# A tail of TensorE matmuls with varied operand shapes and strides, appended after the last batch of the cross-attention kernel

A Trainium2 kernel in Tile, reviewed for correctness before it was run.

## The reference

~~~python
import numpy as np
import jax
import jax.numpy as jnp
def _softmax(x, axis=-1):
    return jax.nn.softmax(x, axis=axis)
def _gelu(x):
    return jax.nn.gelu(x, approximate=True)
def _silu(x):
    return jax.nn.silu(x)
def _sigmoid(x):
    return jax.nn.sigmoid(x)
def _layernorm(x, axis=-1, eps=1e-05):
    m = jnp.mean(x, axis=axis, keepdims=True)
    v = jnp.var(x, axis=axis, keepdims=True)
    return (x - m) / jnp.sqrt(v + eps)
def _scatter_add(tgt, idx, src, axis=0):
    return tgt.at[idx].add(src)
def _segment_sum(src, seg, n):
    return jax.ops.segment_sum(src, seg, n)
kernel_name = 'mk_xattn_seq_d1_seqx_r2_879c67'
def setup_inputs(seed: int=0):
    np.random.seed(seed)
    _w = jnp.asarray
    def _rec_inputs():
        import jax
        import jax.numpy as jnp
        _rk = jax.random.key(seed)
        x = 7.22e-05 + 1 * jax.random.normal(jax.random.fold_in(_rk, 1), (32, 256, 1024), jnp.float32)
        _lenS = 256 - jax.random.randint(jax.random.fold_in(_rk, 7), (32,), 0, max(1, 256 // 4) + 1, jnp.int32)
        _lenS2 = 256 - jax.random.randint(jax.random.fold_in(_rk, 8), (32,), 0, max(1, 256 // 4) + 1, jnp.int32)
        _ctx_2048P = jax.random.normal(jax.random.fold_in(_rk, 11), (32, 16, 1024), jnp.float32)
        _ctx_2048c = jax.random.dirichlet(jax.random.fold_in(_rk, 511), 0.3 * jnp.ones((16,), jnp.float32), (32, 256))
        _ctx_2048t = jnp.einsum('bsk,bkd->bsd', _ctx_2048c, _ctx_2048P)
        _ctx_2048t = _ctx_2048t * jax.lax.rsqrt(jnp.mean(jnp.square(_ctx_2048t)) + 1e-12) * 0.953939
        ctx_2048 = 4.13588e-05 + 0.999923 * (_ctx_2048t + 0.3 * jax.random.normal(jax.random.fold_in(_rk, 611), (32, 256, 1024), jnp.float32))
        return (x, ctx_2048)
    x, ctx_2048 = _rec_inputs()
    def _L0_xattn_setup():
        import jax, jax.numpy as jnp
        import numpy as np
        B, C, N = (8, 256, 1024)
        key = jax.random.key(seed)
        ks = jax.random.split(key, 7)
        s = 1.0 / np.sqrt(C)
        return {'x': jax.random.normal(ks[0], (B, C, N), dtype=jnp.float32), 'y': jax.random.normal(ks[1], (B, C, N), dtype=jnp.float32), 'w_qk': jax.random.normal(ks[2], (C, C), dtype=jnp.float32) * s, 'w_v': jax.random.normal(ks[3], (C, C), dtype=jnp.float32) * s, 'b_v': jax.random.normal(ks[4], (C,), dtype=jnp.float32) * s, 'w_t': jax.random.normal(ks[5], (C, C), dtype=jnp.float32) * s, 'b_t': jax.random.normal(ks[6], (C,), dtype=jnp.float32) * s}
    _L0_xattn_all = _L0_xattn_setup()
    _L0_xattn_in = {k: v for k, v in _L0_xattn_all.items() if k in ('w_qk', 'w_v', 'b_v', 'w_t', 'b_t')}
    del _L0_xattn_all
    return {'x': x, 'ctx_2048': ctx_2048, 'L0_xattn_w_qk': _L0_xattn_in['w_qk'], 'L0_xattn_w_v': _L0_xattn_in['w_v'], 'L0_xattn_b_v': _L0_xattn_in['b_v'], 'L0_xattn_w_t': _L0_xattn_in['w_t'], 'L0_xattn_b_t': _L0_xattn_in['b_t']}
def reference(x, ctx_2048, L0_xattn_w_qk, L0_xattn_w_v, L0_xattn_b_v, L0_xattn_w_t, L0_xattn_b_t):
    import jax
    import jax.numpy as jnp
    def _L0_xattn_ref(x, y, w_qk, w_v, b_v, w_t, b_t):
        import jax, jax.numpy as jnp
        import numpy as np
        B, C, N = (8, 256, 1024)
        x_q = jnp.einsum('oc,bcn->bno', w_qk, y)
        x_k = jnp.einsum('oc,bcn->bon', w_qk, x)
        x_v = jnp.einsum('oc,bcn->bon', w_v, x) + b_v[None, :, None]
        energy = jnp.einsum('bnc,bcm->bnm', x_q, x_k)
        attention = jax.nn.softmax(energy, axis=-1)
        attention = attention / (1e-07 + attention.sum(axis=1, keepdims=True))
        x_r = jnp.einsum('bcn,bnm->bcm', x_v, attention)
        x_r = jax.nn.relu(jnp.einsum('oc,bcn->bon', w_t, x - x_r) + b_t[None, :, None])
        return x + x_r
    x = _L0_xattn_ref(x, ctx_2048, L0_xattn_w_qk, L0_xattn_w_v, L0_xattn_b_v, L0_xattn_w_t, L0_xattn_b_t)
    return x
_drawn_inputs = setup_inputs
def setup_inputs(seed=0):
    import zlib
    import numpy as np
    out = dict(_drawn_inputs(seed))
    spreads = {}
    factors = {}
    for name, (base, spread) in spreads.items():
        noise = np.random.default_rng([zlib.crc32(name.encode()), seed]).standard_normal(out[name].shape)
        drawn = base * np.exp(spread * noise) if base else spread * noise
        out[name] = jnp.asarray(drawn.astype(out[name].dtype))
    for name, factor in factors.items():
        out[name] = (out[name] * factor).astype(out[name].dtype)
    return out
~~~

## The kernel before

This version passed the check below.

~~~python
from contextlib import ExitStack, nullcontext
import concourse.bass as bass
import concourse.tile as tile
from concourse import mybir
from concourse.bass import ts
from concourse.masks import make_identity
from concourse._compat import with_exitstack
F32 = mybir.dt.float32
F32R = mybir.dt.float32r
AF = mybir.ActivationFunctionType
ALU = mybir.AluOpType
AX = mybir.AxisListType
@with_exitstack
def kernel_body(
    ctx: ExitStack,
    tc: tile.TileContext,
    x: bass.AP,
    y: bass.AP,
    w_qk: bass.AP,
    w_v: bass.AP,
    b_v: bass.AP,
    w_t: bass.AP,
    b_t: bass.AP,
    out: bass.AP,
):
    nc = tc.nc
    B, C, N = x.shape
    P = 128
    KC = C // P
    NT = N // P
    MB = 512
    MH = N // MB
    HT = NT // 2
    EPS = 1e-7
    G32 = 32
    NG = P // G32
    NB = N // G32
    UP = 4096.0
    FORMS = 3
    HIGH, LOW, REST = range(FORMS)
    ORDER = (HIGH, REST, LOW)
    const = ctx.enter_context(tc.tile_pool(name="const", bufs=1))
    ps_m = ctx.enter_context(tc.tile_pool(name="ps_m", bufs=1, space=bass.MemoryType.PSUM))
    one = ctx.enter_context(tc.tile_pool(name="one", bufs=1))
    yp = ctx.enter_context(tc.tile_pool(name="yp", bufs=3))
    ep = ctx.enter_context(tc.tile_pool(name="ep", bufs=3))
    rawp = ctx.enter_context(tc.tile_pool(name="rawp", bufs=4))
    sp = ctx.enter_context(tc.tile_pool(name="sp", bufs=4))
    class InOrder:
        def __init__(self, engine):
            self.engine = engine
            self.last = None
        def __getattr__(self, name):
            def call(*args, **kwargs):
                behind = nullcontext() if self.last is None else tc.issue_after(self.last.ins)
                with behind:
                    self.last = getattr(self.engine, name)(*args, **kwargs)
                return self.last
            return call
    pe, dve, act, pool = (InOrder(g) for g in (nc.tensor, nc.vector, nc.scalar, nc.gpsimd))
    load = nc.sync.dma_start
    banks = ps_m.tile([P, 8, MB], F32, name="banks")
    def pair(j):
        return banks[:, 2 * j : 2 * j + 2]
    def flat(p):
        return p.rearrange("p h m -> p (h m)")
    def value(v):
        return v.bitcast(F32)
    def accumulate(into, from_):
        return pool.dma_start(into, from_, accum_op=ALU.add)
    stage = one.tile([P, KC, N], F32, tag="z", name="stage")
    def two(j):
        return stage.rearrange("p k n -> p (k n)")[:, 2 * j * C : 2 * (j + 1) * C].rearrange(
            "p (k c) -> p k c", k=KC
        )
    wqk, wv, wt = two(0), two(1), two(2)
    ident = two(3)[:, 0, :P]
    bv = two(3)[:, 1, 0:KC].rearrange("p (k o) -> p k o", o=1)
    bt = two(3)[:, 1, KC : 2 * KC].rearrange("p (k o) -> p k o", o=1)
    for k, start in enumerate((load, act.dma_start)):
        start(wqk[:, k], w_qk[ts(k, P)])
    def raw(name):
        return rawp.tile([P, N], F32, tag="raw", name=name)
    def raw_x(name, b, k):
        to = raw(f"{name}_{b}_{k}")
        load(to, x[b, ts(k, P)])
        return to
    def y_half(b, half):
        return y[b].rearrange("(k p) n -> p k n", p=P)[:, :, ts(half, MB)]
    x0 = [raw_x("x", 0, k) for k in range(KC)]
    load(wt, w_t.rearrange("(k p) c -> p k c", p=P))
    load(bv, b_v.rearrange("(k p o) -> p k o", p=P, o=1))
    load(wv, w_v.rearrange("(k p) c -> p k c", p=P))
    load(bt, b_t.rearrange("(k p o) -> p k o", p=P, o=1))
    few = const.tile([P, P], F32, name="few")
    dve.memset(few, 0.0)
    parts = const.tile([P, NB, NG + 1], F32, name="parts")
    dve.memset(parts[:, :, NG], EPS)
    sc = const.tile([P, NB, 1], F32, name="sc")
    ubias = const.tile([P, KC, 1], F32, name="ubias")
    xbias = const.tile([P, KC, 1], F32, name="xbias")
    for _ in range(5):
        pe.matmul(banks[:, 7, :P], few, few, start=True, stop=True)
    make_identity(nc, ident)
    def weights(name, ps, by):
        to = const.tile([P, FORMS, KC, C], F32R, name=name)
        for k in range(KC):
            p = ps[k][:, :C]
            high, low, rest = (to[:, j, k] for j in range(FORMS))
            act.mul(high, p, by)
            d = sp.tile([P, C], F32, tag="wd", name=f"{name}d{k}")
            dve.scalar_tensor_tensor(d, p, by, value(high), ALU.mult, ALU.subtract)
            dve.tensor_scalar(low, d, UP, None, ALU.mult)
            dve.scalar_tensor_tensor(rest, p, by, value(low), ALU.mult, ALU.subtract)
        return to
    def soon(forms, from_):
        high, low, rest = forms
        act.copy(high, from_)
        dve.tensor_tensor(rest, from_, value(high), ALU.subtract)
        dve.scalar_tensor_tensor(low, value(high), 1.0 / UP, value(rest), ALU.mult, ALU.add)
    def matmul(into, lhs, rhs, start, stop):
        pe.matmul(into, lhs, rhs, start=start, stop=stop, skip_group_check=True)
    class Queries:
        def __init__(self, q):
            self.b, self.half = divmod(q, MH)
            self.from_ = raw(f"y_{self.b}_{self.half}").rearrange("p (k n) -> p k n", k=KC)
            load(self.from_, y_half(self.b, self.half))
        def high(self):
            self.f = yp.tile([P, FORMS, KC, MB], F32R, tag="yf", name=f"yf_{self.b}_{self.half}")
            act.copy(self.f[:, HIGH], self.from_)
        def minus(self):
            act.mul(self.f[:, REST], value(self.f[:, HIGH]), -1.0)
        def rest(self):
            accumulate(self.f[:, REST], y_half(self.b, self.half))
        def scaled(self):
            act.mul(self.f[:, LOW], value(self.f[:, HIGH]), 1.0 / UP)
        def low(self):
            accumulate(value(self.f[:, LOW]), value(self.f[:, REST]))
        def soon(self):
            self.f = yp.tile([P, FORMS, KC, MB], F32R, tag="yf", name=f"yf_{self.b}_{self.half}")
            soon([self.f[:, j] for j in range(FORMS)], self.from_)
    class Right:
        def __init__(self, p, forms):
            self.p = flat(p)
            self.forms = forms
        def high(self):
            act.mul(self.forms[0], self.p, 1.0 / UP)
        def low(self):
            dve.scalar_tensor_tensor(
                self.forms[1], value(self.forms[0]), -UP, self.p, ALU.mult, ALU.add
            )
        def rest(self):
            dve.scalar_tensor_tensor(
                self.forms[2], self.p, 1.0 / UP, value(self.forms[1]), ALU.mult, ALU.subtract
            )
    class Batch:
        def __init__(self, b):
            self.b = b
            self.at = b % 2
            self.row, self.ef, self.uf = {}, {}, []
        def load_x(self):
            self.xr = [raw_x("x", self.b, k) for k in range(KC)]
        def x_high(self, k):
            if k == 0:
                self.xf = one.tile([P, FORMS, KC, N], F32R, tag="xf", name=f"xf_{self.b}")
            act.copy(self.xf[:, HIGH, k], self.xr[k])
        def x_rest(self, k):
            pool.tensor_tensor(
                self.xf[:, REST, k], self.xr[k], value(self.xf[:, HIGH, k]), ALU.subtract
            )
        def x_scaled(self, k):
            act.mul(self.xf[:, LOW, k], value(self.xf[:, HIGH, k]), 1.0 / UP)
        def x_low(self, k):
            accumulate(value(self.xf[:, LOW, k]), value(self.xf[:, REST, k]))
        def channels(self, p, w, i):
            for h in range(MH):
                for j in ORDER:
                    for k in range(KC):
                        matmul(
                            p[:, h],
                            w[:, j, k, ts(i, P)],
                            self.xf[:, j, k, ts(h, MB)],
                            j == ORDER[0] and k == 0,
                            j == ORDER[-1] and k == KC - 1,
                        )
        def keys(self, i):
            if i == 0:
                self.gf = one.tile([P, FORMS, KC, N], F32R, tag="gf", name=f"gf_{self.b}")
            p = pair((self.at + i) % 2)
            self.channels(p, gw, i)
            return Right(p, [self.gf[:, j, i] for j in range(FORMS)])
        def values(self, q):
            p = pair(2 if q else 3 if self.b == 0 else self.at)
            for t in range(HT):
                for j in ORDER:
                    for k in range(KC):
                        matmul(
                            p[:, t // 2, ts(t % 2, C)],
                            self.xf[:, j, k, ts(q * HT + t, P)],
                            vw[:, j, k],
                            t % 2 == 0 and j == ORDER[0] and k == 0,
                            j == ORDER[-1] and k == KC - 1,
                        )
            u = one.tile([P, FORMS, HT * C], F32R, tag=f"uf{q}", name=f"uf_{self.b}_{q}")
            self.uf.append(u)
            return Right(p, [u[:, j] for j in range(FORMS)])
        def straight(self, c, to=3):
            self.channels(pair(to), tw, c)
            self.x_from = pair(to)
        def straight_out(self, c, halves=None):
            if not hasattr(self, "xe"):
                self.xe = one.tile([P, KC, N], F32, tag="xe", name=f"xe_{self.b}")
            at = slice(0, MH) if halves is None else halves
            act.activation(
                self.xe[:, c].rearrange("p (h m) -> p h m", h=MH)[:, at],
                self.x_from[:, at],
                AF.Identity,
                bias=xbias[:, c],
                scale=1.0,
            )
        def place(self, n):
            return pair((self.at + 1 + n) % 2)
        def energy(self, n):
            p = self.place(n)
            yf = ys[self.b * MH + n // HT].f
            for h in range(MH):
                for j in ORDER:
                    for k in range(KC):
                        matmul(
                            p[:, h],
                            yf[:, j, k, ts(n % HT, P)],
                            self.gf[:, j, k, ts(h, MB)],
                            j == ORDER[0] and k == 0,
                            j == ORDER[-1] and k == KC - 1,
                        )
        def lowest(self, n):
            low = sp.tile([P, 1], F32, tag="nm", name=f"nm_{self.b}_{n}")
            dve.tensor_reduce(low, flat(self.place(n)), AX.X, ALU.min)
            self.row[n] = low
        def exp(self, n):
            rs = sp.tile([P, 1], F32, tag="rs", name=f"rs_{self.b}_{n}")
            p = flat(self.place(n))
            act.activation(p, p, AF.Exp, bias=self.row[n], scale=-1.0, accum_out=rs)
            self.row[n] = rs
        def recip(self, n):
            ri = sp.tile([P, 1], F32, tag="ri", name=f"ri_{self.b}_{n}")
            dve.reciprocal(ri, self.row[n])
            self.row[n] = ri
        def high(self, n, h):
            if h == 0:
                self.ef[n] = ep.tile([P, FORMS, N], F32R, tag="ef", name=f"ef_{self.b}_{n}")
            act.mul(self.ef[n][:, HIGH, ts(h, MB)], self.place(n)[:, h], self.row[n])
        def rest(self, n, h):
            f = self.ef[n][:, :, ts(h, MB)]
            dve.scalar_tensor_tensor(
                f[:, REST], self.place(n)[:, h], self.row[n], value(f[:, HIGH]), ALU.mult, ALU.subtract
            )
        def scaled(self, n):
            act.mul(self.ef[n][:, LOW], value(self.ef[n][:, HIGH]), 1.0 / UP)
        def low(self, n):
            f = self.ef[n]
            pool.tensor_tensor(f[:, LOW], value(f[:, LOW]), value(f[:, REST]), ALU.add)
        def share(self, n):
            p, ri = self.place(n), self.row[n]
            if n == 0:
                self.acc = one.tile([P, N], F32, tag="acc", name=f"acc_{self.b}")
            for h in range(MH):
                a = self.acc[:, ts(h, MB)]
                if n == 0:
                    dve.tensor_scalar(a, p[:, h], ri, None, ALU.mult)
                else:
                    dve.scalar_tensor_tensor(a, p[:, h], ri, a, ALU.mult, ALU.add)
        def forms(self, n):
            for h in range(MH):
                self.high(n, h)
                self.rest(n, h)
            self.scaled(n)
            self.low(n)
        def attention(self, n):
            u = self.uf[n // HT][:, :, ts(n % HT, C)]
            for c in range(KC):
                for h in range(MH):
                    for j in ORDER:
                        matmul(
                            pair(2 + c)[:, h],
                            u[:, j, ts(c, P)],
                            self.ef[n][:, j, ts(h, MB)],
                            n == 0 and j == ORDER[0],
                            n == NT - 1 and j == ORDER[-1],
                        )
        def columns(self):
            dve.tensor_reduce(
                parts[:, :, 0],
                self.acc.rearrange("p (j r) -> p j r", r=G32),
                AX.X,
                ALU.add,
                apply_transpose=True,
            )
        def inverse(self):
            def moved(out_, in_):
                dve.tensor_reduce(out_, in_.unsqueeze(2), AX.X, ALU.add)
            s = sc[:, :, 0]
            for a in range(1, NG):
                moved(parts[:G32, :, a], parts[ts(a, G32), :, 0])
            dve.tensor_reduce(s[:G32], parts[:G32], AX.X, ALU.add)
            dve.reciprocal(s[:G32], s[:G32])
            moved(s[G32 : 2 * G32], s[:G32])
            moved(s[2 * G32 :], s[: 2 * G32])
            rc = one.tile([P, NB, G32], F32, tag="rc", name=f"rc_{self.b}")
            self.rc = rc.rearrange("p j r -> p (j r)")
            dve.transpose(self.rc, sc.to_broadcast([P, NB, G32]))
        def divided(self, c):
            if c == 0:
                self.z = one.tile([P, KC, N], F32, tag="z", name=f"z_{self.b}")
            dve.scalar_tensor_tensor(
                self.z[:, c], flat(pair(2 + c)), ubias[:, c], self.rc, ALU.add, ALU.mult
            )
        def joined(self, c):
            pool.tensor_tensor(self.z[:, c], self.z[:, c], self.xe[:, c], ALU.add)
        def relu(self, c):
            act.activation(self.z[:, c], self.z[:, c], AF.Relu)
        def load_out(self):
            self.xo = [raw_x("xo", self.b, c) for c in range(KC)]
        def put(self, c):
            pool.tensor_tensor(self.z[:, c], self.z[:, c], self.xo[c], ALU.add)
            load(out[self.b, ts(c, P)], self.z[:, c])
        def finish(self):
            z = one.tile([P, KC, N], F32, tag="z", name=f"z_{self.b}")
            for c in range(KC):
                for h in range(MH):
                    at = ts(h, MB)
                    zh, xh = z[:, c, at], self.xo[c][:, at]
                    dve.scalar_tensor_tensor(
                        zh, pair(2 + c)[:, h], ubias[:, c], self.rc[:, at], ALU.add, ALU.mult
                    )
                    dve.tensor_tensor(zh, zh, self.xe[:, c, at], ALU.add)
                    if h == 0:
                        act.activation(zh, zh, AF.Relu)
                        pool.tensor_tensor(zh, zh, xh, ALU.add)
                    else:
                        dve.scalar_tensor_tensor(zh, zh, 0.0, xh, ALU.max, ALU.add)
                    load(out[self.b, ts(c, P), at], zh)
    ys = {}
    cur = Batch(0)
    for q in range(3):
        ys[q] = Queries(q) if q < 2 else None
    pg = [banks[:, i] for i in range(KC)]
    for i in range(KC):
        for k in range(KC):
            pe.matmul(
                pg[i][:, :C], wqk[:, k, ts(i, P)], wqk[:, k, :], start=(k == 0), stop=(k == KC - 1)
            )
    cur.xf = one.tile([P, FORMS, KC, N], F32R, tag="xf", name="xf_0")
    xs = [[cur.xf[:, j, k] for j in range(FORMS)] for k in range(KC)]
    soon(xs[0], x0[0])
    gw = weights("gw", pg, -UP)
    soon(xs[1], x0[1])
    pt = [banks[:, 2 + i] for i in range(KC)]
    for i in range(KC):
        for k in range(KC):
            pe.transpose(pt[i][:, ts(k, P)], wt[:, k, ts(i, P)], ident)
    wtT = one.tile([P, N], F32, tag="acc", name="wtT")[:, : KC * C].rearrange(
        "p (k c) -> p k c", k=KC
    )
    for k in range(KC):
        act.copy(wtT[:, k], pt[k][:, :C])
    pw = [banks[:, 4 + i] for i in range(KC)]
    for i in range(KC):
        for k in range(KC):
            pe.matmul(
                pw[i][:, :C], wv[:, k, ts(i, P)], wtT[:, k, :], start=(k == 0), stop=(k == KC - 1)
            )
    pb = banks[:, 6]
    for i in range(KC):
        for k in range(KC):
            pe.matmul(
                pb[:, i : i + 1], wtT[:, k, ts(i, P)], bv[:, k], start=(k == 0), stop=(k == KC - 1)
            )
    tw = weights("tw", pt, 1.0)
    vw = weights("vw", pw, -UP)
    for k in range(KC):
        act.mul(ubias[:, k], pb[:, k : k + 1], EPS)
        dve.tensor_tensor(xbias[:, k], bt[:, k], pb[:, k : k + 1], ALU.subtract)
    k0 = cur.keys(0)
    k0.high()
    k0.low()
    k0.rest()
    k1 = cur.keys(1)
    ys[0].soon()
    k1.high()
    k1.low()
    k1.rest()
    ys[2] = Queries(2)
    for q in (1, 2):
        ys[q].high()
        ys[q].minus()
        ys[q].rest()
        ys[q].scaled()
    last = None
    for b in range(B):
        more = b + 1 < B
        nxt = Batch(b + 1)
        first = b == 0
        v0 = cur.values(0)
        v0.high()
        if first or not more:
            v0.low()
        if first:
            v1 = cur.values(1)
        cur.energy(0)
        cur.lowest(0)
        if first:
            v0.rest()
        else:
            if more:
                v0.low()
            v1 = cur.values(1)
        cur.exp(0)
        cur.recip(0)
        v1.high()
        if first:
            cur.energy(1)
            for q in (1, 2):
                ys[q].low()
        else:
            v0.rest()
        cur.forms(0)
        if first:
            v1.low()
            v1.rest()
        if more:
            cur.straight(0)
            cur.straight_out(0)
        if not first:
            last.relu(0)
            last.load_out()
            last.put(0)
        cur.share(0)
        if not first:
            v1.low()
            cur.energy(1)
        cur.lowest(1)
        if not first:
            v1.rest()
        cur.exp(1)
        cur.recip(1)
        if more:
            cur.straight(1)
            cur.straight_out(1, ts(0, 1))
        for h in range(MH):
            cur.high(1, h)
            cur.rest(1, h)
        if more:
            cur.straight_out(1, ts(1, 1))
        cur.scaled(1)
        cur.low(1)
        if more:
            nxt.load_x()
        cur.energy(2)
        cur.share(1)
        for n in range(2, NT):
            if n > 2:
                cur.energy(n)
            cur.lowest(n)
            if n > 2:
                cur.share(n - 1)
            cur.exp(n)
            cur.recip(n)
            cur.forms(n)
            cur.attention(n - 2)
            if more and n == 2:
                nxt.x_high(0)
                nxt.x_rest(0)
            elif more and n == 3:
                nxt.x_high(1)
                nxt.x_rest(1)
                nxt.x_scaled(0)
            elif more and n == 4:
                nxt.x_scaled(1)
                nxt.x_low(0)
                nxt.x_low(1)
            if last and n == 5:
                last.relu(1)
                last.put(1)
        if more:
            k0 = nxt.keys(0)
        else:
            cur.load_out()
            cur.straight(0, nxt.at)
            cur.straight_out(0)
        cur.share(NT - 1)
        if more:
            k0.high()
            k0.low()
            k0.rest()
        cur.columns()
        cur.inverse()
        cur.attention(NT - 2)
        later = [q for q in (2 * b + 3, 2 * b + 4) if q < B * MH]
        if more:
            k1 = nxt.keys(1)
        else:
            cur.straight(1, 1 - nxt.at)
            cur.straight_out(1)
        for q in later:
            ys[q] = Queries(q)
            ys[q].high()
            ys[q].minus()
            if more and q == later[0]:
                k1.high()
            ys[q].rest()
            ys[q].scaled()
        if more:
            k1.low()
            k1.rest()
        cur.attention(NT - 1)
        if more:
            for c in range(KC):
                cur.divided(c)
                cur.joined(c)
        else:
            cur.finish()
        for q in later:
            ys[q].low()
        last, cur = cur, nxt
_INS = [
    "x", "ctx_2048", "L0_xattn_w_qk", "L0_xattn_w_v", "L0_xattn_b_v", "L0_xattn_w_t", "L0_xattn_b_t",
]
_OUTS = [((32, 256, 1024), "float32")]
def kernel(**inputs):
    import numpy as _np
    import concourse.bacc as _bacc
    import concourse.tile as _tile
    from concourse import mybir as _mybir
    from concourse.bass_utils import run_bass_kernel_spmd as _run
    nc = _bacc.Bacc("TRN2", target_bir_lowering=False, num_devices=1)
    arrays, args = {}, []
    for name in _INS:
        a = _np.ascontiguousarray(inputs[name])
        arrays[f"in_{name}_dram"] = a
        args.append(nc.dram_tensor(f"in_{name}_dram", a.shape, _mybir.dt.from_np(a.dtype), kind="ExternalInput").ap())
    for i, (shape, dtype) in enumerate(_OUTS):
        dt = _mybir.dt.from_np(_np.dtype(dtype))
        args.append(nc.dram_tensor(f"out_{i}_dram", shape, dt, kind="ExternalOutput").ap())
    with _tile.TileContext(nc) as tc:
        kernel_body(tc, *args)
    r = _run(nc, [arrays], core_ids=[0])
    got = tuple(r.results[0][f"out_{i}_dram"] for i in range(len(_OUTS)))
    return got[0]
~~~

## The change

After the batch loop, the kernel runs short series of matmuls on data still in SBUF, so that a trace shows how TensorE's rate depends on operand form. The series vary the number of stationary columns, the stationary and moving strides, zero-step broadcasts, half the partitions, permuted moving patterns, a shorter moving operand, rotating banks and bf16. All results go to PSUM banks that the attention no longer needs, and nothing reads them. The 32 batches and their stores stay as they were.

~~~diff
--- before.py
+++ after.py
@@ -522,8 +522,38 @@
             cur.finish()
         for q in later:
             ys[q].low()
         last, cur = cur, nxt
+    BF = mybir.dt.bfloat16
+    def run(lhs, rhs, count=12, into=None):
+        into = banks[:, 7] if into is None else into
+        for i in range(count):
+            matmul(into, lhs, rhs, i == 0, i == count - 1)
+    wide = gw.rearrange("p j k c -> p (j k c)")
+    move = last.xf.rearrange("p j k n -> p (j k n)")
+    few16 = one.tile([P, 2 * N], BF, tag="acc", name="few16")
+    act.copy(few16[:, :N], value(move[:, :N]))
+    ones = wide[:, :P]
+    flow = move[:, :MB]
+    run(ones, flow, 40)
+    run(wide[:, :64], flow, into=banks[:64, 7])
+    run(wide[:, :32], flow, into=banks[:32, 7])
+    run(wide[:, : 2 * P : 2], flow)
+    run(wide[:, : 4 * P : 4], flow)
+    run(wide[:, : 8 * P : 8], flow)
+    run(ones, move[:, : 2 * MB : 2])
+    run(ones, move[:, : 4 * MB : 4])
+    run(ones, move[:, :1].to_broadcast([P, MB]))
+    run(wide[:, :1].to_broadcast([P, P]), flow)
+    run(wide[:64, :P], move[:64, :MB])
+    run(wide[64:, :P], move[64:, :MB])
+    run(ones, move[:, : 2 * MB].rearrange("p (b a) -> p a b", a=2)[:, :, : MB // 2])
+    run(ones, move[:, :MB].rearrange("p (b a) -> p a b", a=2))
+    run(ones, move[:, :MB].rearrange("p (b a) -> p a b", a=16))
+    run(ones, move[:, 0:384], into=banks[:, 7, :384])
+    for i in range(12):
+        matmul(banks[:, 4 + i % 4], ones, flow, True, True)
+    run(few16[:, :P], few16[:, :MB])
 _INS = [
     "x", "ctx_2048", "L0_xattn_w_qk", "L0_xattn_w_v", "L0_xattn_b_v", "L0_xattn_w_t", "L0_xattn_b_t",
 ]
 _OUTS = [((32, 256, 1024), "float32")]
~~~

## The check

The check is the build for the chip, then a run in the instruction-level simulator with its race detector on. The run must end, and the outputs must be finite and agree with the reference within bounds. The ways it can end:

A. it passes
B. a data race: two accesses to the same memory (SBUF, PSUM or DRAM) that nothing orders, a PSUM bank conflict among them
C. a semaphore race: a wait that different increments can meet, or an increment or clear that is not ordered with a wait and can change what the wait sees
D. deadlock or hang: instructions wait on each other for ever, whether the build finds the cycle, the simulator stops, or the run times out
E. NaN or inf turns up in an output or on the way
F. wrong values: finite, but they differ from the reference by more than the check allows
G. a read of memory that was never written or still holds another tile's data, or an access out of bounds
H. the build refuses the kernel: no space, an operand or instruction that the hardware rules do not allow, or a check of the builder such as low-precision accumulation
I. the chip stops the program with an error

## The review, before the run

**Effect on the output.** The added code contains no DMA and writes neither `out` nor any `z` tile. It writes only `few16` and PSUM banks 4 to 7. Wrong values could arise only if it overwrote something that `finish` still needs.

**PSUM banks 4–7.** The last readers are in `cur.finish()`, where `dve.scalar_tensor_tensor(zh, pair(2 + c)[:, h], ...)` reads banks 4 to 7. The new writes go through the same tile, `banks`, so Tile sees a write after a read on bank 7 and makes PE wait for that DVE read. The rotating series `banks[:, 4 + i % 4]` is covered in the same way. PE order is kept by `InOrder`. No engine reads the new results, so no later reader can collide.

**Accumulation bits.** Each `run` passes `i == 0` as start and writes one fixed region. The `banks[:64, 7]`, `banks[:32, 7]` and `[:384]` series each begin with their own start. The rotating series starts every matmul. Nothing adds onto unwritten data.

**`last.xf`.** After `last, cur = cur, nxt` at b = 31, `last` is Batch(31). Its `xf` was made in trip 30 by `nxt.x_high(0)`. Trip 31 has `more` false, so no later tile takes tag `xf`. The flattened row has 3·2·1024 = 6144 elements. The furthest read is `: 4 * MB : 4`, below 2048, which is exactly the two HIGH rows, both written by `act.copy`.

**`gw`.** This is a `const` tile with its own name, and it is never replaced. The flattened row is 1536 long and the furthest read is `: 8 * P : 8`, below 1024. That covers HIGH and LOW, both written in `weights`.

**`few16`.** It takes tag `acc` in a one-buffer pool. 2·1024 bf16 is 4096 bytes, the size of the earlier `[P, N]` F32 tiles. The previous holder, `acc_31`, has its last access in `columns()`, well before, and nothing it depends on waits for `few16`, so there is no slot cycle. Only `[:, :N]` is written, and reads stop at column 512.

**Shapes.** The 64- and 32-column stationary operands match the 64- and 32-partition outputs. `[P, 2, 256]` and `[P, 16, 32]` moving patterns both hold 512 elements, as the output does. `: 2 * MB` split with a = 2 gives `[P, 2, 512]`, cut to 256. The broadcasts start from `[P, 1]`. Every output is at most 512 fp32 in one bank.

**Numerics.** `gw` carries a factor of 4096, but even forty sums over 128 products stay far inside fp32 range. No NaN source exists.

**Doubtful: operand rules.** The earlier float32r matmuls all used K = 128, M = 128 and unit steps. The tail adds steps of 2, 4 and 8, step 0 on both operands, K = 64 at partitions 0 and 64, and a 3-D moving operand against a 2-D output. A builder rule on float32r patterns, or a strict shape comparison, would refuse one of these. No code shown states such a rule. All innermost counts are even, all output starts are at partition 0, and the row starts 0 and 64 are legal tile positions.

**Doubtful: row tiles.** `run(wide[:64, :P], ...)` is followed directly by `run(wide[64:, :P], ...)`, and both write bank 7 over all four quadrants. The Trainium skill, "PSUM — Partial Sum Buffer", says that writes from different row tiles into one bank and quadrant can collide on silicon. The handover is a real hardware hazard. In the simulated check it is two writes of one engine in program order, on a bank whose accesses Tile tracks, so a report is less likely.

The place that deserves the least trust is this pair of half-partition series, together with the strided and permuted float32r operands.

Chances: A 0.72, B 0.07, C 0.01, D 0.02, E 0.01, F 0.01, G 0.02, H 0.13, I 0.01.

Forecast: A

## The result

The version failed with a data race.

~~~text
PsumBankConflict: PSUM bank conflict (core 0): PE WRITE(banks_76) and the earlier PE WRITE(banks_76) both use PSUM bank 7, partitions 0-31, and nothing orders them: the earlier instruction is PE instruction #9397 and engine PE is only synchronized with PE instructions through #9237. PSUM collision: two Tensor Engine matmuls from different row tiles (stationary operands at SBUF partitions 0 and 64, tiling mode 64x128) write the same PSUM bank quadrant (partitions 0-127 and 0-127) without ordering. The PE array runs different row tiles of one tiling mode concurrently; on trn2 this is NRT error 1004 (PSUM_COLLISION) at 4 or more fp32 columns per matmul and silently wrong sums at 1-2 columns. Order the two with a semaphore wait, or put them on different banks. (neuron-cc's scheduler fences such pairs, in a pass concourse does not run; Tile serializes the accesses to each PSUM bank.)
Prior Instruction I-15744 :  PE Matmult out=[dt.float32@banks_76_set+3584:[[4096, 128], [1, 512]]] in=[dt.float32r@xf_31_14857_set:[[6144, 64], [1, 512]], dt.float32r@gw_116_set:[[1536, 64], [1, 128]]] start_tensor_calc=False stop_tensor_calc=True tile_size=(64, 128) tile_position=(0, 0) 
Current Instruction I-15745 :  PE Matmult out=[dt.float32@banks_76_set+3584:[[4096, 128], [1, 512]]] in=[dt.float32r@xf_31_14857_set+393216:[[6144, 64], [1, 512]], dt.float32r@gw_116_set+98304:[[1536, 64], [1, 128]]] start_tensor_calc=True stop_tensor_calc=False tile_size=(64, 128) tile_position=(64, 0) 
~~~

## The repair

A later version passed the same check. Against the failing version:

~~~diff
--- before.py
+++ after.py
@@ -544,8 +544,6 @@
     run(ones, move[:, : 4 * MB : 4])
     run(ones, move[:, :1].to_broadcast([P, MB]))
     run(wide[:, :1].to_broadcast([P, P]), flow)
-    run(wide[:64, :P], move[:64, :MB])
-    run(wide[64:, :P], move[64:, :MB])
     run(ones, move[:, : 2 * MB].rearrange("p (b a) -> p a b", a=2)[:, :, : MB // 2])
     run(ones, move[:, :MB].rearrange("p (b a) -> p a b", a=2))
     run(ones, move[:, :MB].rearrange("p (b a) -> p a b", a=16))
~~~

## Why

The fault is the handover between two adjacent lines of the tail:

`run(wide[:64, :P], move[:64, :MB])`
`run(wide[64:, :P], move[64:, :MB])`

Both leave `into` at its default, `banks[:, 7]`. Both produce 128 output partitions and 512 columns. Each contracts over only 64 SBUF partitions, so each uses a half-height tile of the array: `tile_size=(64, 128)` at `tile_position=(0, 0)` and at `(64, 0)`. These are two row tiles of one tiling mode. As the tool says, the array runs such tiles concurrently. Two matmuls issued one after the other can then write bank 7, partitions 0 to 127, at the same time.

The printed flags identify the pair. The earlier instruction has start False and stop True, so it is `i == 11` of the first series. The later one has start True and stop False, so it is `i == 0` of the second. The offsets agree: 393216 = 64 · 6144 and 98304 = 64 · 1536, which is partition 64 of `xf` and `gw`. Inside each series the row tile stays the same, so the conflict lies between the two series.

Nothing else orders the two. `InOrder` puts each call behind the last with `tc.issue_after(self.last.ins)`. That adds a NoSync edge: it fixes the order of issue but emits no wait.

The instruction numbers fit a tail without any wait of PE on PE. Up to the end of the first half series the tail issues 40 + 12 · 10 = 160 matmuls. 9397 − 160 = 9237, the number through which the tool counts PE as synchronized. If each matmul counts as one PE instruction, the last PE work known complete is the one just before the tail. The tail's first write to bank 7 waits for the DVE reads in `finish`, which themselves wait for the attention matmuls. That would explain the 9237, but it is an inference.

The repair deletes both lines and changes nothing else. This is a cure. Every other matmul in the kernel contracts over 128 partitions, so no second row tile remains. The cost is that the half-height measurements are gone.

All the other tail lines stayed: strides, broadcasts, permuted patterns, 64- and 32-column stationary operands, a shorter moving operand, rotating banks and bf16. They passed, so without the pair they raise no report. Deleting only one of the two lines, or giving the second a different bank such as `into=banks[:, 6]`, should also satisfy the rule in the message. Neither was run.

The evidence does not settle why Tile emitted no wait here, although the message itself says that it serializes accesses to each bank. It also does not show whether a full-height series between the two would have been accepted, since that changes tiling mode but adds no semaphore.

## On a chip

Yes, it would probably do harm. The Trainium skill, "PSUM — Partial Sum Buffer", records that two TensorE writes from different row tiles of one tiling mode into one bank and quadrant raise error 1004 at four or more fp32 columns, and these matmuls write 512. No chip run of this kernel is shown; the colliding results are never read, so the expected harm is the error status rather than a wrong `out`.

## The review in hindsight

The review found the exact pair, quoted both calls, cited the collision rule, and listed the place among those deserving least trust. It then gave B only 0.07 and forecast A.

The step that went wrong is this: "In the simulated check it is two writes of one engine in program order, on a bank whose accesses Tile tracks, so a report is less likely." It assumed without checking that program order on PE counts as ordering, and that bank tracking yields a wait between two PE instructions. The earlier line "PE order is kept by `InOrder`" is true of the order of issue, but it says nothing about overlap.

The code argued against it. `InOrder` uses only `tc.issue_after`, which is a NoSync edge. Different row tiles of one tiling mode run concurrently, so program order does not keep their PSUM writes apart. The check was also stated to include a race detector.

The larger doubt, 0.13 on operand rules, is closed by the repaired version for the operands it keeps: the strided, zero-step and permuted float32r operands pass. The K = 64 operands are not in it, but the failing version was stopped by the race and not by the build.

## What to carry to other kernels

When a change adds matmuls that contract over fewer than 128 partitions, write down each one's start partition in SBUF and its output bank and partitions. If two of them at different start partitions write the same bank and quadrant, check what keeps them apart: the message asks for a semaphore wait between them or for different banks. An issue-order edge on one engine is not such a wait, because TensorE runs different row tiles of one tiling mode at the same time.
